# Re-timed software pipeline of a two-layer graph kernel in raw Bass: new look-ahead and look-behind distances, new per-slot order on the GpSimd and Scalar queues, and a drain that alternates PSUM bank pairs

A Trainium2 kernel in raw Bass, reviewed for correctness before it was run.

## The reference

~~~python
import numpy as np
import jax
import jax.numpy as jnp
def _softmax(x, axis=-1):
    return jax.nn.softmax(x, axis=axis)
def _gelu(x):
    return jax.nn.gelu(x, approximate=True)
def _silu(x):
    return jax.nn.silu(x)
def _sigmoid(x):
    return jax.nn.sigmoid(x)
def _layernorm(x, axis=-1, eps=1e-5):
    m = jnp.mean(x, axis=axis, keepdims=True)
    v = jnp.var(x, axis=axis, keepdims=True)
    return (x - m) / jnp.sqrt(v + eps)
def _scatter_add(tgt, idx, src, axis=0):
    return tgt.at[idx].add(src)
def _segment_sum(src, seg, n):
    return jax.ops.segment_sum(src, seg, n)
kernel_name = 'mk_adj_preln_d2_adj_512_28f7ba'
def setup_inputs(seed: int = 0):
    np.random.seed(seed)
    _w = jnp.asarray
    def _rec_inputs():
        import jax
        import jax.numpy as jnp
        _gk = jax.random.key(seed)
        x = -0.001547 + 1.001 * jax.random.normal(jax.random.fold_in(_gk, 1), (128, 128, 512), jnp.float32)
        _w = (1.0 + jnp.arange(128, dtype=jnp.float32)) ** -0.5
        _w = _w / _w.mean()
        _pij = jnp.clip(0.125 * _w[:, None] * _w[None, :], 0.0, 1.0)
        _a = jax.random.uniform(jax.random.fold_in(_gk, 2), (128, 128)) < _pij
        _a = jnp.logical_or(_a, jnp.swapaxes(_a, -1, -2))
        _a = jnp.logical_or(_a, jnp.eye(128, dtype=bool))
        _af = _a.astype(jnp.float32)
        _af = _af * jax.random.uniform(jax.random.fold_in(_gk, 3), (128, 128), jnp.float32, 0.05, 0.237401)
        adj = _af
        return x, adj
    x, adj = _rec_inputs()
    def _L0_gnn_setup():
        import jax, jax.numpy as jnp
        import numpy as np
        key = jax.random.key(seed)
        k1, k2, k3, k4 = jax.random.split(key, 4)
        B, D, N = (4, 128, 512)
        scale = 1.0 / np.sqrt(2 * D)
        x = jax.random.normal(k1, (B, D, N), dtype=jnp.float32)
        W1 = jax.random.normal(k2, (D, D), dtype=jnp.float32) * scale
        W2 = jax.random.normal(k3, (D, D), dtype=jnp.float32) * scale
        b = jax.random.normal(k4, (D,), dtype=jnp.float32) * scale
        return {'x': x, 'W1': W1, 'W2': W2, 'b': b}
    _L0_gnn_all = _L0_gnn_setup()
    _L0_gnn_in = {k: v for k, v in _L0_gnn_all.items() if k in ('b', )}
    del _L0_gnn_all
    def _L1_gnn_setup():
        import jax, jax.numpy as jnp
        import numpy as np
        B, N, D = (4, 2048, 512)
        H, HD = (8, 64)
        key = jax.random.key(seed)
        ks = jax.random.split(key, 6)
        x = jax.random.normal(ks[0], (B, N, D), dtype=jnp.float32)
        adj = (jax.random.uniform(ks[1], (N, N)) < 0.1).astype(jnp.float32)
        adj = jnp.maximum(adj, jnp.eye(N, dtype=jnp.float32))
        s = 0.02
        Wq = jax.random.normal(ks[2], (D, H * HD), dtype=jnp.float32) * s
        Wk = jax.random.normal(ks[3], (D, H * HD), dtype=jnp.float32) * s
        Wv = jax.random.normal(ks[4], (D, H * HD), dtype=jnp.float32) * s
        bq = jnp.zeros((H * HD,), dtype=jnp.float32)
        bk = jnp.zeros((H * HD,), dtype=jnp.float32)
        bv = jnp.zeros((H * HD,), dtype=jnp.float32)
        return {'x': x, 'adj': adj, 'Wq': Wq, 'bq': bq, 'Wk': Wk, 'bk': bk, 'Wv': Wv, 'bv': bv}
    _L1_gnn_all = _L1_gnn_setup()
    _L1_gnn_in = {k: v for k, v in _L1_gnn_all.items() if k in ('Wq', 'bq', 'Wk', 'bk', 'Wv', 'bv', )}
    del _L1_gnn_all
    return {
        "x": x,
        "adj": adj,
        "L0_gnn_b": _L0_gnn_in["b"],
        "L1_gnn_Wq": _L1_gnn_in["Wq"],
        "L1_gnn_bq": _L1_gnn_in["bq"],
        "L1_gnn_Wk": _L1_gnn_in["Wk"],
        "L1_gnn_bk": _L1_gnn_in["bk"],
        "L1_gnn_Wv": _L1_gnn_in["Wv"],
        "L1_gnn_bv": _L1_gnn_in["bv"],
    }
def reference(x, adj, L0_gnn_b, L1_gnn_Wq, L1_gnn_bq, L1_gnn_Wk, L1_gnn_bk, L1_gnn_Wv, L1_gnn_bv):
    import jax
    import jax.numpy as jnp
    def _L0_gnn_ref(x, W1, W2, b):
        import jax, jax.numpy as jnp
        import numpy as np
        A = jnp.einsum('od,bdn->bon', W1, x)
        C = jnp.einsum('od,bdn->bon', W2, x) + b[None, :, None]
        pre = A[:, :, None, :] + (C - A)[:, :, :, None]
        out = jnp.max(jax.nn.relu(pre), axis=-1)
        return out
    def _L1_gnn_ref(x, adj, Wq, bq, Wk, bk, Wv, bv):
        import jax, jax.numpy as jnp
        import numpy as np
        B, N, D = (4, 2048, 512)
        H, HD = (8, 64)
        b, n, _ = x.shape
        q = (x @ Wq + bq).reshape(b, n, H, HD)
        k = (x @ Wk + bk).reshape(b, n, H, HD)
        v = (x @ Wv + bv).reshape(b, n, H, HD)
        scores = jnp.einsum('bihd,bjhd->bhij', q, k) / jnp.sqrt(jnp.float32(HD))
        mask = jnp.where(adj == 0, jnp.float32(-1000000000.0), jnp.float32(0.0))
        scores = scores + mask[None, None, :, :]
        weights = jax.nn.softmax(scores, axis=-1)
        out = jnp.einsum('bhij,bjhd->bihd', weights, v)
        return out.reshape(b, n, H * HD)
    h = jnp.maximum(_layernorm(x, axis=-1), 0.0)
    x = x + _L0_gnn_ref(h, adj, adj, L0_gnn_b)
    h = jnp.maximum(_layernorm(x, axis=-1), 0.0)
    x = x + _L1_gnn_ref(h, adj, L1_gnn_Wq, L1_gnn_bq, L1_gnn_Wk, L1_gnn_bk, L1_gnn_Wv, L1_gnn_bv)
    return x
_drawn_inputs = setup_inputs
def setup_inputs(seed=0):
    import zlib
    import numpy as np
    out = dict(_drawn_inputs(seed))
    spreads = {'L1_gnn_bq': (0.0, 0.8), 'L1_gnn_bk': (0.0, 0.8), 'L1_gnn_bv': (0.0, 0.302)}
    factors = {'L0_gnn_b': 3.242, 'L1_gnn_Wq': 8.0, 'L1_gnn_Wk': 8.0}
    for name, (base, spread) in spreads.items():
        noise = np.random.default_rng([zlib.crc32(name.encode()), seed]).standard_normal(out[name].shape)
        drawn = base * np.exp(spread * noise) if base else spread * noise
        out[name] = jnp.asarray(drawn.astype(out[name].dtype))
    for name, factor in factors.items():
        out[name] = (out[name] * factor).astype(out[name].dtype)
    return out
~~~

## The kernel before

This version passed the check below.

~~~python
from contextlib import ExitStack
import numpy as np
import concourse.bass as bass
from concourse import mybir
ALU = mybir.AluOpType
ACT = mybir.ActivationFunctionType
F32 = mybir.dt.float32
F16 = mybir.dt.float16
U32 = mybir.dt.uint32
AX = mybir.AxisListType
P = 128
H, HD = 8, 64
GROUP = 4
RING = 8
H_SCALE = 2.0 ** 11
W_SCALE = 2.0 ** 14
P_SCALE = 2.0 ** -21
BIAS_SHARE = 2.0 ** -8
EXP_BITS = 0x7F800000
NORM_AHEAD, PREP_AHEAD, ATTN_BEHIND = 6, 4, 4
LOAD_AHEAD, X1_AHEAD, OUT_BEHIND = 8, 3, 5
def graph_layers(nc, x, adj, b0, wq, bq, wk, bk, wv, bv, out):
    B, N, D = x.shape
    assert N == P and D == H * HD and B % (2 * GROUP) == 0
    KC = D // P
    VW = HD + 1
    VP = HD + 2
    with ExitStack() as ctx:
        def sb(name, shape, dt=F32):
            return ctx.enter_context(nc.sbuf_tensor(name, shape, dt))
        def ps(name, shape, dt=F32):
            return ctx.enter_context(nc.psum_tensor(name, shape, dt))
        def sem(name):
            return ctx.enter_context(nc.semaphore(name))
        ident = sb("ident", [P, P])
        ident16 = sb("ident16", [P, P], F16)
        ones = sb("ones", [P, P])
        adj_sb = sb("adj_sb", [P, P])
        mask8 = sb("mask8", [P, P])
        adjT = sb("adjT", [P, 2, P], F16)
        w_raw = sb("w_raw", [P, 3, KC, D])
        w16 = sb("w16", [P, 3, 2, KC, D], F16)
        bqk = sb("bqk", [P, 2, KC])
        b0_col = sb("b0_col", [P, 1])
        bv_rows = sb("bv_rows", [P, D])
        peak = sb("peak", [P, 4])
        peak_all = sb("peak_all", [P, 4])
        peak_min = sb("peak_min", [P, 4])
        pow2 = sb("pow2", [P, 4])
        pow2_inv = sb("pow2_inv", [P, 4])
        pow2_inv15 = sb("pow2_inv15", [P, 4])
        pow2_invx = sb("pow2_invx", [P, 4])
        up = sb("up", [P, 4])
        down = sb("down", [P, 4])
        undo = sb("undo", [P, 3])
        redo = sb("redo", [P, 2])
        score_scale = sb("score_scale", [P, 1])
        bqk_peak = sb("bqk_peak", [P, 2])
        w_peak = sb("w_peak", [P, 2])
        bqk_up = sb("bqk_up", [P, 2, KC])
        minus_half = sb("minus_half", [P, 1])
        eps = sb("eps", [P, 1])
        plus_minus = sb("plus_minus", [P, 2])
        x_in = sb("x_in", [P, RING, D])
        xbv = sb("xbv", [P, D])
        x1 = sb("x1", [P, RING, D])
        y = sb("y", [P, 2, D])
        stats = sb("stats", [P, 2, 6])
        mean_var = sb("mean_var", [P, 2, 2])
        var_eps = sb("var_eps", [P, 2, 1])
        inv_std = sb("inv_std", [P, 2, 1])
        h_mul = sb("h_mul", [P, 2, 2])
        h_add = sb("h_add", [P, 2, 1])
        h32 = sb("h32", [P, 2, D])
        h16 = sb("h16", [P, 4, 2, D], F16)
        hT = sb("hT", [P, 2, 2, KC, GROUP, P], F16)
        a_max = sb("a_max", [P, RING, 1])
        c_col = sb("c_col", [P, RING, 1])
        qk32 = sb("qk32", [P, 2, GROUP * P])
        qkT = sb("qkT", [P, 2, 2, 2, KC, GROUP, P], F16)
        v16 = sb("v16", [P, 2, 2, GROUP, H, VP], F16)
        masked = sb("masked", [P, H, P])
        row_max = sb("row_max", [P, H])
        shifted = sb("shifted", [P, H, P])
        probs = sb("probs", [P, H, P])
        probsT = sb("probsT", [P, 2, H, P], F16)
        inv_sum = sb("inv_sum", [P, 2, H // 2])
        out_scale = sb("out_scale", [P, 2, H // 2])
        attn = sb("attn", [P, 2, D])
        ring = ps("ring", [P, 4, 512])
        sc = ps("sc", [P, 2, 512])
        o_ps = ps("o_ps", [P, 2, 512])
        o_view = o_ps[:, :, 0:H // 2 * VW].rearrange("p t (h e) -> p t h e", e=VW)
        x_loaded = [sem(f"x_loaded{i}") for i in range(RING)]
        y_stored = [sem(f"y_stored{i}") for i in range(2)]
        adj_loaded, w_loaded, bias_loaded = sem("adj_loaded"), sem("w_loaded"), sem("bias_loaded")
        ident_step, pool_const = sem("ident_step"), sem("pool_const")
        peak_done, peak_all_done, scale_step, scale_done = sem("peak_done"), sem("peak_all_done"), sem("scale_step"), sem("scale_done")
        mask_done, adjT_ready, heads_done, rests_done = sem("mask_done"), sem("adjT_ready"), sem("heads_done"), sem("rests_done")
        bn_done, mv_done, norm_step, norm_done = sem("bn_done"), sem("mv_done"), sem("norm_step"), sem("norm_done")
        h32_done, h_head_done, h_rest_done = sem("h32_done"), sem("h_head_done"), sem("h_rest_done")
        t_ready, t_evac = sem("t_ready"), sem("t_evac")
        a_ready, a_evac = sem("a_ready"), sem("a_evac")
        qk_ready, qk_evac, qk_head_done, qk_rest_done = sem("qk_ready"), sem("qk_evac"), sem("qk_head_done"), sem("qk_rest_done")
        v_ready, v_head_done, v_evac = sem("v_ready"), sem("v_head_done"), sem("v_evac")
        s_ready, masked_done, max_done, shifted_done, probs_done = (
            sem("s_ready"), sem("masked_done"), sem("max_done"), sem("shifted_done"), sem("probs_done"))
        pt_ready, pt_head_done, pt_evac = sem("pt_ready"), sem("pt_head_done"), sem("pt_evac")
        o_ready, inv_sum_done, out_scale_done, o_evac = sem("o_ready"), sem("inv_sum_done"), sem("out_scale_done"), sem("o_evac")
        c_done, xc_done, x1_done, y_done = sem("c_done"), sem("xc_done"), sem("x1_done"), sem("y_done")
        def wait(eng, s, count):
            if not isinstance(count, int) or count > 0:
                eng.wait_ge(s, count)
        def in_range(base, k):
            return not isinstance(base, int) or 0 <= base + k < B
        def ring_place(k, i):
            return (5 * k + i) % 4
        def qk_place(k, u, part):
            return qkT[:, k // GROUP % 2, part, u // KC, u % KC, :, :].rearrange("p g n -> p (g n)")
        def slots(eng, slot):
            for k in range(RING):
                slot(0, k)
            with eng.Fori(RING, B - 2 * RING + 1, RING) as base:
                for k in range(RING):
                    slot(base, k)
            for k in range(RING):
                slot(B - RING, k)
            for k in range(GROUP + 1):
                slot(B, k)
        block = ctx.enter_context(nc.Block())
        @block.sync
        def _(sp):
            def load(base, k):
                if in_range(base, k):
                    wait(sp, x1_done, base + k - RING + 1)
                    sp.dma_start(x_in[:, k % RING, :], x[base + k, :, :]).then_inc(x_loaded[k % RING], 16)
            def store(base, k):
                if in_range(base, k):
                    sp.wait_ge(y_done, base + k + 1)
                    sp.dma_start(out[base + k, :, :], y[:, k % 2, :]).then_inc(y_stored[k % 2], 16)
            load(0, 0)
            sp.dma_start(adj_sb[:, :], adj).then_inc(adj_loaded, 16)
            load(0, 1)
            for j, w in enumerate((wq, wk, wv)):
                sp.dma_start(w_raw[:, j, :, :], w.rearrange("(c p) n -> p c n", p=P)).then_inc(w_loaded, 16)
            sp.dma_start(b0_col[:, :], b0.rearrange("(p a) -> p a", a=1)).then_inc(bias_loaded, 16)
            sp.dma_start(bqk[:, 0, :], bq.rearrange("(c p) -> p c", p=P), allow_slow_non_contiguous=True).then_inc(bias_loaded, 16)
            sp.dma_start(bqk[:, 1, :], bk.rearrange("(c p) -> p c", p=P), allow_slow_non_contiguous=True).then_inc(bias_loaded, 16)
            sp.dma_start(bv_rows[:, :], bv.partition_broadcast(P)).then_inc(bias_loaded, 16)
            for k in range(2, LOAD_AHEAD):
                load(0, k)
            def slot(base, k):
                store(base, k - OUT_BEHIND)
                load(base, k + LOAD_AHEAD)
            slots(sp, slot)
            for k in range(2):
                sp.wait_ge(y_stored[k], 16 * (B // 2))
        @block.gpsimd
        def _(pool):
            pool.memset(ident[:, :], 0.0).then_inc(ident_step, 1)
            pool.memset(minus_half[:, :], -0.5).then_inc(pool_const, 1)
            pool.memset(eps[:, :], 1e-5).then_inc(pool_const, 1)
            pool.memset(plus_minus[:, 0:1], H_SCALE).then_inc(pool_const, 1)
            pool.memset(plus_minus[:, 1:2], -H_SCALE).then_inc(pool_const, 1)
            pool.wait_ge(ident_step, 1)
            pool.affine_select(out=ident[:, :], in_=ident[:, :], compare_op=ALU.not_equal, fill=1.0, base=0,
                               pattern=[[-1, P]], channel_multiplier=1).then_inc(ident_step, 1)
            pool.wait_ge(ident_step, 2)
            pool.tensor_copy(ident16[:, :], ident[:, :]).then_inc(pool_const, 1)
            pool.wait_ge(pool_const, 4)
            def norm_scales(base, k):
                if in_range(base, k):
                    r = k % 2
                    m = base + k
                    pool.wait_ge(mv_done, m + 1)
                    pool.tensor_tensor(var_eps[:, r, :], mean_var[:, r, 1:2], eps[:, :], ALU.add).then_inc(norm_step, 1)
                    pool.wait_ge(norm_step, 3 * m + 1)
                    pool.tensor_tensor(inv_std[:, r, :], var_eps[:, r, :], minus_half[:, :],
                                       ALU.pow).then_inc(norm_step, 1)
                    pool.wait_ge(norm_step, 3 * m + 2)
                    wait(pool, h_head_done, m - 1)
                    wait(pool, h32_done, m - 1)
                    pool.tensor_tensor(h_mul[:, r, :], inv_std[:, r, :].to_broadcast([P, 2]), plus_minus[:, :],
                                       ALU.mult).then_inc(norm_step, 1)
                    pool.wait_ge(norm_step, 3 * m + 3)
                    pool.tensor_tensor(h_add[:, r, :], mean_var[:, r, 0:1], h_mul[:, r, 1:2],
                                       ALU.mult).then_inc(norm_done, 1)
            def rest(base, k):
                if in_range(base, k):
                    pool.wait_ge(h32_done, base + k + 1)
                    pool.wait_ge(h_head_done, base + k + 1)
                    wait(pool, a_ready, base + k - 3)
                    pool.tensor_tensor(h16[:, k % 4, 1, :], h32[:, k % 2, :], h16[:, k % 4, 0, :],
                                       ALU.subtract).then_inc(h_rest_done, 1)
            def finish(base, k):
                if in_range(base, k):
                    m = base + k
                    pool.wait_ge(o_evac, m + 1)
                    pool.wait_ge(x1_done, m + 1)
                    wait(pool, y_stored[k % 2], (m - k % 2) * 8)
                    pool.tensor_tensor(y[:, k % 2, :], attn[:, k % 2, :], x1[:, k % RING, :],
                                       ALU.add).then_inc(y_done, 1)
            def add_c(base, k):
                if in_range(base, k):
                    m = base + k
                    wait(pool, y_done, m - RING + 1)
                    wait(pool, x1_done, m)
                    pool.tensor_tensor(xbv[:, :], x_in[:, k % RING, :], bv_rows[:, :], ALU.add).then_inc(xc_done, 1)
                    pool.wait_ge(xc_done, m + 1)
                    pool.wait_ge(c_done, m + 1)
                    pool.tensor_tensor(x1[:, k % RING, :], xbv[:, :],
                                       c_col[:, k % RING, :].to_broadcast([P, D]), ALU.add).then_inc(x1_done, 1)
            def qk_rest(base, k, u):
                if in_range(base, k):
                    count = 2 * (base + k) + u % 2 + 1
                    pool.wait_ge(qk_evac, count)
                    pool.wait_ge(qk_head_done, count)
                    pool.tensor_tensor(qk_place(k, u, 1), qk32[:, u % 2, :], qk_place(k, u, 0),
                                       ALU.subtract).then_inc(qk_rest_done, 1)
            norm_scales(0, 0)
            pool.wait_ge(peak_done, 6)
            pool.partition_all_reduce(peak_all[:, :], peak[:, :], P, bass.bass_isa.ReduceOp.max).then_inc(peak_all_done, 1)
            for k in range(NORM_AHEAD):
                if k:
                    norm_scales(0, k)
                rest(0, k)
            pool.wait_ge(bias_loaded, 64)
            for k in range(X1_AHEAD):
                add_c(0, k)
            def slot(base, k):
                u = 2 * (k % GROUP)
                finish(base, k - OUT_BEHIND)
                add_c(base, k + X1_AHEAD)
                norm_scales(base, k + NORM_AHEAD)
                qk_rest(base, k, u)
                qk_rest(base, k, u + 1)
                rest(base, k + NORM_AHEAD)
            slots(pool, slot)
        @block.scalar
        def _(act):
            def normalise(base, k):
                if in_range(base, k):
                    m = base + k
                    act.wait_ge(norm_done, m + 1)
                    wait(act, h_rest_done, m - 1)
                    wait(act, a_ready, m - 3)
                    args = dict(scale=h_mul[:, k % 2, 0:1], bias=h_add[:, k % 2, :])
                    nc.scalar.activation(h32[:, k % 2, :], x_in[:, k % RING, :], ACT.Relu, **args).then_inc(h32_done, 1)
                    nc.scalar.activation(h16[:, k % 4, 0, :], x_in[:, k % RING, :], ACT.Relu, **args).then_inc(h_head_done, 1)
            def qk_out(base, k, u):
                if in_range(base, k):
                    count = 2 * (base + k) + u % 2 + 1
                    act.wait_ge(qk_ready, count)
                    place = ring[:, ring_place(k, 1 + u % 2), :]
                    bias = bqk_up[:, u // KC, u % KC:u % KC + 1]
                    nc.scalar.activation(qk_place(k, u, 0), place, ACT.Identity, scale=P_SCALE, bias=bias).then_inc(qk_head_done, 1)
                    wait(act, qk_rest_done, count - 2)
                    nc.scalar.activation(qk32[:, u % 2, :], place, ACT.Identity, scale=P_SCALE, bias=bias).then_inc(qk_evac, 1)
            def v_head(base, k):
                if in_range(base, k):
                    act.wait_ge(v_ready, base + k + 1)
                    nc.scalar.activation(v16[:, 0, k // GROUP % 2, k % GROUP, :, 0:HD],
                                         ring[:, ring_place(k, 4), :].rearrange("p (h d) -> p h d", d=HD),
                                         ACT.Copy, scale=P_SCALE).then_inc(v_head_done, 1)
            def exps(base, k):
                if in_range(base, k):
                    m = base + k
                    act.wait_ge(shifted_done, m + 1)
                    wait(act, pt_ready, m)
                    nc.scalar.activation(probs[:, :, :], shifted[:, :, :], ACT.Exp, scale=HD ** -0.5).then_inc(probs_done, 1)
            def probs_head(base, k):
                if in_range(base, k):
                    m = base + k
                    act.wait_ge(pt_ready, m + 1)
                    wait(act, o_ready, m)
                    nc.scalar.activation(probsT[:, 0, :, :].rearrange("p h n -> p (h n)"),
                                         sc[:, :, :].rearrange("p t n -> p (t n)"), ACT.Copy).then_inc(pt_head_done, 1)
            def c_of(base, k):
                if in_range(base, k):
                    m = base + k
                    act.wait_ge(a_evac, m + 1)
                    wait(act, x1_done, m - RING + 1)
                    nc.scalar.activation(c_col[:, k % RING, :], a_max[:, k % RING, :], ACT.Relu, scale=down[:, 3:4],
                                         bias=b0_col[:, :]).then_inc(c_done, 1)
            normalise(0, 0)
            act.wait_ge(scale_done, 2)
            act.wait_ge(adjT_ready, 1)
            nc.scalar.activation(adjT[:, 0, :], ring[:, 0, 0:P], ACT.Identity, scale=up[:, 3:4]).then_inc(heads_done, 1)
            for j in range(3):
                nc.scalar.activation(w16[:, j, 0, :, :], w_raw[:, j, :, :], ACT.Identity, scale=up[:, j:j + 1]).then_inc(heads_done, 1)
            for k in range(1, NORM_AHEAD):
                normalise(0, k)
            act.wait_ge(bias_loaded, 64)
            act.wait_ge(scale_done, 6)
            for k in range(X1_AHEAD):
                c_of(0, k)
            def slot(base, k):
                u = 2 * (k % GROUP)
                v_head(base, k - 1)
                c_of(base, k + X1_AHEAD)
                qk_out(base, k, u)
                exps(base, k - ATTN_BEHIND)
                qk_out(base, k, u + 1)
                probs_head(base, k - ATTN_BEHIND)
                normalise(base, k + NORM_AHEAD)
            slots(act, slot)
        @block.vector
        def _(dve):
            def stats_of(base, k):
                if in_range(base, k):
                    m = base + k
                    dve.wait_ge(x_loaded[k % RING], 16 * 1 + (m - k % RING) * 2)
                    nc.vector.bn_stats(stats[:, k % 2, :], x_in[:, k % RING, :]).then_inc(bn_done, 1)
            def moments_wait(base, k):
                if in_range(base, k):
                    dve.wait_ge(bn_done, base + k + 1)
                    wait(dve, norm_done, base + k - 1)
            def moments_of(base, k):
                if in_range(base, k):
                    nc.vector.bn_aggr(mean_var[:, k % 2, :], stats[:, k % 2, :]).then_inc(mv_done, 1)
            def transpose_out(base, k, place):
                if in_range(base, k):
                    m = base + k
                    dve.wait_ge(t_ready, m + 1)
                    nc.vector.tensor_copy(
                        hT[:, k // GROUP % 2, :, :, k % GROUP, :].rearrange("p s c n -> p (s c) n"),
                        ring[:, place, :].bitcast(F16).rearrange("p (s n) -> p s n", n=P)).then_inc(t_evac, 1)
            def adjacency_out(base, k, place):
                if in_range(base, k):
                    m = base + k
                    dve.wait_ge(a_ready, m + 1)
                    wait(dve, c_done, m - RING + 1)
                    nc.vector.tensor_reduce(a_max[:, k % RING, :], ring[:, place, :], AX.X, ALU.max).then_inc(a_evac, 1)
            def v_rest(base, k):
                if in_range(base, k):
                    dve.wait_ge(v_head_done, base + k + 1)
                    nc.vector.scalar_tensor_tensor(
                        v16[:, 1, k // GROUP % 2, k % GROUP, :, 0:HD],
                        ring[:, ring_place(k, 4), :].rearrange("p (h d) -> p h d", d=HD), P_SCALE,
                        v16[:, 0, k // GROUP % 2, k % GROUP, :, 0:HD], ALU.mult, ALU.subtract).then_inc(v_evac, 1)
            def probs_rest(base, k):
                if in_range(base, k):
                    dve.wait_ge(pt_head_done, base + k + 1)
                    nc.vector.tensor_tensor(probsT[:, 1, :, :].rearrange("p h n -> p (h n)"),
                                            sc[:, :, :].rearrange("p t n -> p (t n)"),
                                            probsT[:, 0, :, :].rearrange("p h n -> p (h n)"), ALU.subtract).then_inc(pt_evac, 1)
            def softmax_shift(base, k):
                if in_range(base, k):
                    m = base + k
                    dve.wait_ge(s_ready, m + 1)
                    nc.vector.scalar_tensor_tensor(masked[:, :, :], sc[:, :, :].rearrange("p t (h n) -> p (t h) n", n=P),
                                                   score_scale[:, :], mask8[:, :].unsqueeze(1).to_broadcast([P, H, P]),
                                                   ALU.mult, ALU.add).then_inc(masked_done, 1)
                    dve.wait_ge(masked_done, m + 1)
                    nc.vector.tensor_reduce(row_max[:, :], masked[:, :, :], AX.X, ALU.max).then_inc(max_done, 1)
                    dve.wait_ge(max_done, m + 1)
                    wait(dve, probs_done, m)
                    nc.vector.tensor_tensor(shifted[:, :, :], masked[:, :, :],
                                            row_max[:, :].unsqueeze(2).to_broadcast([P, H, P]), ALU.subtract).then_inc(shifted_done, 1)
            def attention_out(base, k):
                if in_range(base, k):
                    m = base + k
                    dve.wait_ge(o_ready, m + 1)
                    nc.vector.reciprocal(inv_sum[:, :, :], o_view[:, :, :, HD]).then_inc(inv_sum_done, 1)
                    dve.wait_ge(inv_sum_done, m + 1)
                    nc.vector.tensor_scalar(out_scale[:, :, :], inv_sum[:, :, :], undo[:, 2:3], None,
                                            ALU.mult).then_inc(out_scale_done, 1)
                    dve.wait_ge(out_scale_done, m + 1)
                    wait(dve, y_done, m - 1)
                    nc.vector.tensor_tensor(attn[:, k % 2, :].rearrange("p (t h d) -> p t h d", t=2, d=HD),
                                            o_view[:, :, :, 0:HD],
                                            out_scale[:, :, :].unsqueeze(3).to_broadcast([P, 2, H // 2, HD]),
                                            ALU.mult).then_inc(o_evac, 1)
            stats_of(0, 0)
            moments_wait(0, 0)
            moments_of(0, 0)
            dve.wait_ge(adj_loaded, 16)
            nc.vector.tensor_reduce(peak[:, 3:4], adj_sb[:, :], AX.X, ALU.max, apply_absolute_value=True).then_inc(peak_done, 1)
            nc.vector.tensor_scalar(mask8[:, :], adj_sb[:, :], 0.0, -8e9, ALU.is_equal, ALU.mult).then_inc(mask_done, 1)
            nc.vector.memset(v16[:, 0, :, :, :, HD:VW].rearrange("p a g h e -> p (a g h) e"), 1.0).then_inc(mask_done, 1)
            dve.wait_ge(w_loaded, 48)
            for j in range(3):
                nc.vector.tensor_reduce(w_peak[:, j:j + 1] if j < 2 else peak[:, 2:3],
                                        w_raw[:, j, :, :].rearrange("p c n -> p (c n)"), AX.X, ALU.max,
                                        apply_absolute_value=True).then_inc(peak_done, 1)
            dve.wait_ge(bias_loaded, 64)
            nc.vector.tensor_reduce(bqk_peak[:, :], bqk[:, :, :], AX.X, ALU.max, apply_absolute_value=True).then_inc(peak_done, 1)
            dve.wait_ge(peak_done, 5)
            nc.vector.scalar_tensor_tensor(peak[:, 0:2], bqk_peak[:, :], BIAS_SHARE, w_peak[:, :], ALU.mult, ALU.max).then_inc(peak_done, 1)
            dve.wait_ge(peak_all_done, 1)
            nc.vector.tensor_scalar(peak_min[:, :], peak_all[:, :], 2.0 ** -40, None, ALU.max).then_inc(scale_step, 1)
            dve.wait_ge(scale_step, 1)
            nc.vector.tensor_scalar(pow2[:, :].bitcast(U32), peak_min[:, :].bitcast(U32), EXP_BITS, None,
                                    ALU.bitwise_and).then_inc(scale_step, 1)
            dve.wait_ge(scale_step, 2)
            nc.vector.reciprocal(pow2_inv[:, :], pow2[:, :]).then_inc(scale_step, 1)
            dve.wait_ge(scale_step, 3)
            nc.vector.tensor_scalar(pow2_inv15[:, :], pow2_inv[:, :], 1.5, None, ALU.mult).then_inc(scale_step, 1)
            dve.wait_ge(scale_step, 4)
            nc.vector.tensor_scalar(pow2_invx[:, :].bitcast(U32), pow2_inv15[:, :].bitcast(U32), EXP_BITS, None,
                                    ALU.bitwise_and).then_inc(scale_step, 1)
            dve.wait_ge(scale_step, 5)
            nc.vector.tensor_scalar(up[:, :], pow2_invx[:, :], W_SCALE, None, ALU.mult).then_inc(scale_done, 1)
            nc.vector.tensor_scalar(down[:, :], pow2[:, :], 1.0 / (W_SCALE * H_SCALE), None, ALU.mult).then_inc(scale_done, 1)
            dve.wait_ge(scale_done, 2)
            nc.vector.tensor_scalar(undo[:, :], down[:, 0:3], 1.0 / P_SCALE, None, ALU.mult).then_inc(scale_done, 1)
            nc.vector.tensor_scalar(redo[:, :], up[:, 0:2], H_SCALE * P_SCALE, None, ALU.mult).then_inc(scale_done, 1)
            dve.wait_ge(scale_done, 4)
            nc.vector.tensor_tensor(score_scale[:, :], undo[:, 0:1], undo[:, 1:2], ALU.mult).then_inc(scale_done, 1)
            nc.vector.tensor_tensor(bqk_up[:, :, :], bqk[:, :, :], redo[:, :].unsqueeze(2).to_broadcast([P, 2, KC]),
                                    ALU.mult).then_inc(scale_done, 1)
            dve.wait_ge(heads_done, 1)
            nc.vector.scalar_tensor_tensor(adjT[:, 1, :], ring[:, 0, 0:P], up[:, 3:4], adjT[:, 0, :],
                                           ALU.mult, ALU.subtract).then_inc(rests_done, 1)
            for k in range(1, GROUP):
                stats_of(0, k)
                moments_wait(0, k)
                moments_of(0, k)
            for j in range(3):
                dve.wait_ge(heads_done, j + 2)
                nc.vector.scalar_tensor_tensor(w16[:, j, 1, :, :].rearrange("p c n -> p (c n)"),
                                               w_raw[:, j, :, :].rearrange("p c n -> p (c n)"), up[:, j:j + 1],
                                               w16[:, j, 0, :, :].rearrange("p c n -> p (c n)"),
                                               ALU.mult, ALU.subtract).then_inc(rests_done, 1)
            for k in range(GROUP, NORM_AHEAD):
                stats_of(0, k)
                moments_wait(0, k)
                moments_of(0, k)
            for k in range(PREP_AHEAD):
                transpose_out(0, k, 2 * k % 4)
                adjacency_out(0, k, (2 * k + 1) % 4)
            dve.wait_ge(mask_done, 2)
            dve.wait_ge(scale_done, 6)
            def slot(base, k):
                transpose_out(base, k + PREP_AHEAD, ring_place(k, 0))
                softmax_shift(base, k - ATTN_BEHIND)
                v_rest(base, k - 1)
                attention_out(base, k - OUT_BEHIND)
                stats_of(base, k + NORM_AHEAD)
                moments_wait(base, k + NORM_AHEAD)
                adjacency_out(base, k + PREP_AHEAD, ring_place(k, 3))
                moments_of(base, k + NORM_AHEAD)
                probs_rest(base, k - ATTN_BEHIND)
            slots(dve, slot)
        @block.tensor
        def _(pe):
            PAIRS = ((0, 0), (0, 1), (1, 0))
            def transposes(base, k, place):
                if in_range(base, k):
                    pe.wait_ge(h_rest_done, base + k + 1)
                    t = ring[:, place, :].bitcast(F16)
                    for s in range(2):
                        for c in range(KC):
                            i = s * KC + c
                            last = nc.tensor.transpose(t[:, i * P:(i + 1) * P], h16[:, k % 4, s, c * P:(c + 1) * P], ident16[:, :])
                    last.then_inc(t_ready, 1)
            def adjacency(base, k, place):
                if in_range(base, k):
                    for i, (s, t) in enumerate(PAIRS):
                        last = nc.tensor.matmul(ring[:, place, :], adjT[:, s, :], h16[:, k % 4, t, :],
                                                start=(i == 0), stop=(i == 2))
                    last.then_inc(a_ready, 1)
            def qk_chunk(base, k, u, place):
                if in_range(base, k):
                    j, col = u // KC, u % KC
                    for c in range(KC):
                        for i, (s, t) in enumerate(PAIRS):
                            last = nc.tensor.matmul(ring[:, place, :], w16[:, j, s, c, col * P:(col + 1) * P],
                                                    hT[:, k // GROUP % 2, t, c, :, :].rearrange("p g n -> p (g n)"),
                                                    start=(c == 0 and i == 0), stop=(c == KC - 1 and i == 2))
                    last.then_inc(qk_ready, 1)
            def v_rows(base, k, place):
                if in_range(base, k):
                    for c in range(KC):
                        for i, (s, t) in enumerate(PAIRS):
                            last = nc.tensor.matmul(ring[:, place, :], hT[:, k // GROUP % 2, s, c, k % GROUP, :],
                                                    w16[:, 2, t, c, :], start=(c == 0 and i == 0),
                                                    stop=(c == KC - 1 and i == 2))
                    last.then_inc(v_ready, 1)
            def scores(base, k, groups_done):
                if in_range(base, k):
                    m = base + k
                    pe.wait_ge(qk_rest_done, groups_done)
                    wait(pe, pt_evac, m)
                    for c in range(KC):
                        for i, (s, t) in enumerate(PAIRS):
                            for half in range(2):
                                rows = slice(half * HD, half * HD + HD)
                                last = nc.tensor.matmul(sc[:, half, c * P:(c + 1) * P],
                                                        qkT[rows, k // GROUP % 2, s, 0, c, k % GROUP, :],
                                                        qkT[rows, k // GROUP % 2, t, 1, c, k % GROUP, :],
                                                        start=(i == 0), stop=(i == 2))
                    last.then_inc(s_ready, 1)
            def probs_transposed(base, k):
                if in_range(base, k):
                    pe.wait_ge(probs_done, base + k + 1)
                    for i in range(H):
                        last = nc.tensor.transpose(sc[:, i // 4, i % 4 * P:(i % 4 + 1) * P], probs[:, i, :], ident[:, :])
                    last.then_inc(pt_ready, 1)
            def probs_times_v(base, k):
                if in_range(base, k):
                    m = base + k
                    pe.wait_ge(pt_evac, m + 1)
                    pe.wait_ge(v_evac, m + 1)
                    wait(pe, o_evac, m)
                    for h in range(H):
                        for i, (s, t) in enumerate(PAIRS):
                            w = HD if t else VW
                            last = nc.tensor.matmul(o_view[:, h // 4, h % 4, 0:w], probsT[:, s, h % 2 * 4 + h // 2, :],
                                                    v16[:, t, k // GROUP % 2, k % GROUP, h, 0:w],
                                                    start=(i == 0), stop=(i == 2))
                    last.then_inc(o_ready, 1)
            pe.wait_ge(ident_step, 2)
            pe.wait_ge(adj_loaded, 16)
            nc.tensor.transpose(ring[:, 0, 0:P], adj_sb[:, :], ident[:, :]).then_inc(adjT_ready, 1)
            pe.wait_ge(rests_done, 1)
            pe.wait_ge(pool_const, 5)
            for k in range(PREP_AHEAD):
                if k >= 2:
                    pe.wait_ge(t_evac, k - 1)
                    pe.wait_ge(a_evac, k - 1)
                transposes(0, k, 2 * k % 4)
                adjacency(0, k, (2 * k + 1) % 4)
            pe.wait_ge(rests_done, 4)
            def slot(base, k):
                n = base + k
                u = 2 * (k % GROUP)
                if isinstance(base, int) and n == 0:
                    pe.wait_ge(t_evac, PREP_AHEAD)
                    pe.wait_ge(a_evac, PREP_AHEAD)
                if in_range(base, k + PREP_AHEAD):
                    wait(pe, qk_evac, 2 * n - 1)
                transposes(base, k + PREP_AHEAD, ring_place(k, 0))
                scores(base, k - ATTN_BEHIND, 2 * (n - k % GROUP))
                if in_range(base, k):
                    if k % GROUP == 0:
                        pe.wait_ge(t_evac, n + GROUP)
                    wait(pe, qk_evac, 2 * n)
                qk_chunk(base, k, u, ring_place(k, 1))
                if in_range(base, k):
                    pe.wait_ge(a_evac, n + PREP_AHEAD if not isinstance(base, int) else min(n + PREP_AHEAD, B))
                qk_chunk(base, k, u + 1, ring_place(k, 2))
                probs_transposed(base, k - ATTN_BEHIND)
                if in_range(base, k + PREP_AHEAD):
                    wait(pe, v_evac, n)
                adjacency(base, k + PREP_AHEAD, ring_place(k, 3))
                if in_range(base, k):
                    wait(pe, t_evac, n + PREP_AHEAD + 1 if not isinstance(base, int) else min(n + PREP_AHEAD + 1, B))
                    wait(pe, qk_evac, 2 * n - 1)
                v_rows(base, k, ring_place(k, 4))
                probs_times_v(base, k - ATTN_BEHIND)
            slots(pe, slot)
_INS = ["x", "adj", "L0_gnn_b", "L1_gnn_Wq", "L1_gnn_bq", "L1_gnn_Wk", "L1_gnn_bk", "L1_gnn_Wv", "L1_gnn_bv"]
def kernel(**inputs):
    import concourse.bacc as _bacc
    from concourse.bass_utils import run_bass_kernel_spmd as _run
    nc = _bacc.Bacc("TRN2", target_bir_lowering=False, num_devices=1)
    arrays, args = {}, []
    for name in _INS:
        a = np.ascontiguousarray(inputs[name])
        arrays[f"in_{name}"] = a
        args.append(nc.dram_tensor(f"in_{name}", a.shape, mybir.dt.from_np(a.dtype), kind="ExternalInput").ap())
    out = nc.dram_tensor("out_x", inputs["x"].shape, F32, kind="ExternalOutput").ap()
    graph_layers(nc, *args, out)
    r = _run(nc, [arrays], core_ids=[0])
    return r.results[0]["out_x"]
~~~

## The change

The change gives the moments step its own distance, `MOMENTS_AHEAD`, and runs attention one slot later, so that each engine's inputs are ready a slot before they are needed. On GpSimd and ScalarE the work that TensorE waits for (`rest`, `normalise`, the first `qk_rest`) moves to the front of the slot. The trailing slots are replaced by an explicit tail. There the last five graphs alternate between `sc` and the first two banks of `ring`, so one graph's scores overlap the previous graph's softmax.

~~~diff
--- before.py
+++ after.py
@@ -16,10 +16,10 @@
 W_SCALE = 2.0 ** 14
 P_SCALE = 2.0 ** -21
 BIAS_SHARE = 2.0 ** -8
 EXP_BITS = 0x7F800000
-NORM_AHEAD, PREP_AHEAD, ATTN_BEHIND = 6, 4, 4
-LOAD_AHEAD, X1_AHEAD, OUT_BEHIND = 8, 3, 5
+LOAD_AHEAD, MOMENTS_AHEAD, NORM_AHEAD, PREP_AHEAD, X1_AHEAD = 8, 6, 5, 4, 2
+ATTN_BEHIND, OUT_BEHIND = 5, 6
 def graph_layers(nc, x, adj, b0, wq, bq, wk, bk, wv, bv, out):
     B, N, D = x.shape
     assert N == P and D == H * HD and B % (2 * GROUP) == 0
     KC = D // P
@@ -116,18 +116,18 @@
         def ring_place(k, i):
             return (5 * k + i) % 4
         def qk_place(k, u, part):
             return qkT[:, k // GROUP % 2, part, u // KC, u % KC, :, :].rearrange("p g n -> p (g n)")
+        TAIL = [(B, k) for k in range(-ATTN_BEHIND, 0)]
+        pairs_of_banks = (sc, ring)
         def slots(eng, slot):
             for k in range(RING):
                 slot(0, k)
             with eng.Fori(RING, B - 2 * RING + 1, RING) as base:
                 for k in range(RING):
                     slot(base, k)
             for k in range(RING):
                 slot(B - RING, k)
-            for k in range(GROUP + 1):
-                slot(B, k)
         block = ctx.enter_context(nc.Block())
         @block.sync
         def _(sp):
             def load(base, k):
@@ -152,8 +152,10 @@
             def slot(base, k):
                 store(base, k - OUT_BEHIND)
                 load(base, k + LOAD_AHEAD)
             slots(sp, slot)
+            for k in range(-OUT_BEHIND, 0):
+                store(B, k)
             for k in range(2):
                 sp.wait_ge(y_stored[k], 16 * (B // 2))
         @block.gpsimd
         def _(pool):
@@ -219,24 +221,27 @@
                                        ALU.subtract).then_inc(qk_rest_done, 1)
             norm_scales(0, 0)
             pool.wait_ge(peak_done, 6)
             pool.partition_all_reduce(peak_all[:, :], peak[:, :], P, bass.bass_isa.ReduceOp.max).then_inc(peak_all_done, 1)
-            for k in range(NORM_AHEAD):
+            for k in range(MOMENTS_AHEAD):
                 if k:
                     norm_scales(0, k)
-                rest(0, k)
+                if k < NORM_AHEAD:
+                    rest(0, k)
             pool.wait_ge(bias_loaded, 64)
             for k in range(X1_AHEAD):
                 add_c(0, k)
             def slot(base, k):
                 u = 2 * (k % GROUP)
+                add_c(base, k + X1_AHEAD)
+                rest(base, k + NORM_AHEAD)
+                qk_rest(base, k, u)
                 finish(base, k - OUT_BEHIND)
-                add_c(base, k + X1_AHEAD)
-                norm_scales(base, k + NORM_AHEAD)
-                qk_rest(base, k, u)
+                norm_scales(base, k + MOMENTS_AHEAD)
                 qk_rest(base, k, u + 1)
-                rest(base, k + NORM_AHEAD)
             slots(pool, slot)
+            for k in range(-OUT_BEHIND, 0):
+                finish(B, k)
         @block.scalar
         def _(act):
             def normalise(base, k):
                 if in_range(base, k):
@@ -267,15 +272,15 @@
                     m = base + k
                     act.wait_ge(shifted_done, m + 1)
                     wait(act, pt_ready, m)
                     nc.scalar.activation(probs[:, :, :], shifted[:, :, :], ACT.Exp, scale=HD ** -0.5).then_inc(probs_done, 1)
-            def probs_head(base, k):
+            def probs_head(base, k, banks=sc):
                 if in_range(base, k):
                     m = base + k
                     act.wait_ge(pt_ready, m + 1)
                     wait(act, o_ready, m)
                     nc.scalar.activation(probsT[:, 0, :, :].rearrange("p h n -> p (h n)"),
-                                         sc[:, :, :].rearrange("p t n -> p (t n)"), ACT.Copy).then_inc(pt_head_done, 1)
+                                         banks[:, 0:2, :].rearrange("p t n -> p (t n)"), ACT.Copy).then_inc(pt_head_done, 1)
             def c_of(base, k):
                 if in_range(base, k):
                     m = base + k
                     act.wait_ge(a_evac, m + 1)
@@ -297,14 +302,20 @@
             def slot(base, k):
                 u = 2 * (k % GROUP)
                 v_head(base, k - 1)
                 c_of(base, k + X1_AHEAD)
+                normalise(base, k + NORM_AHEAD)
                 qk_out(base, k, u)
                 exps(base, k - ATTN_BEHIND)
                 qk_out(base, k, u + 1)
                 probs_head(base, k - ATTN_BEHIND)
-                normalise(base, k + NORM_AHEAD)
             slots(act, slot)
+            v_head(B, -1)
+            exps(*TAIL[0])
+            for i, graph in enumerate(TAIL):
+                probs_head(*graph, pairs_of_banks[i % 2])
+                if i + 1 < len(TAIL):
+                    exps(*TAIL[i + 1])
         @block.vector
         def _(dve):
             def stats_of(base, k):
                 if in_range(base, k):
@@ -337,19 +348,19 @@
                     nc.vector.scalar_tensor_tensor(
                         v16[:, 1, k // GROUP % 2, k % GROUP, :, 0:HD],
                         ring[:, ring_place(k, 4), :].rearrange("p (h d) -> p h d", d=HD), P_SCALE,
                         v16[:, 0, k // GROUP % 2, k % GROUP, :, 0:HD], ALU.mult, ALU.subtract).then_inc(v_evac, 1)
-            def probs_rest(base, k):
+            def probs_rest(base, k, banks=sc):
                 if in_range(base, k):
                     dve.wait_ge(pt_head_done, base + k + 1)
                     nc.vector.tensor_tensor(probsT[:, 1, :, :].rearrange("p h n -> p (h n)"),
-                                            sc[:, :, :].rearrange("p t n -> p (t n)"),
+                                            banks[:, 0:2, :].rearrange("p t n -> p (t n)"),
                                             probsT[:, 0, :, :].rearrange("p h n -> p (h n)"), ALU.subtract).then_inc(pt_evac, 1)
-            def softmax_shift(base, k):
+            def softmax_shift(base, k, banks=sc):
                 if in_range(base, k):
                     m = base + k
                     dve.wait_ge(s_ready, m + 1)
-                    nc.vector.scalar_tensor_tensor(masked[:, :, :], sc[:, :, :].rearrange("p t (h n) -> p (t h) n", n=P),
+                    nc.vector.scalar_tensor_tensor(masked[:, :, :], banks[:, 0:2, :].rearrange("p t (h n) -> p (t h) n", n=P),
                                                    score_scale[:, :], mask8[:, :].unsqueeze(1).to_broadcast([P, H, P]),
                                                    ALU.mult, ALU.add).then_inc(masked_done, 1)
                     dve.wait_ge(masked_done, m + 1)
                     nc.vector.tensor_reduce(row_max[:, :], masked[:, :, :], AX.X, ALU.max).then_inc(max_done, 1)
@@ -421,9 +432,9 @@
                 nc.vector.scalar_tensor_tensor(w16[:, j, 1, :, :].rearrange("p c n -> p (c n)"),
                                                w_raw[:, j, :, :].rearrange("p c n -> p (c n)"), up[:, j:j + 1],
                                                w16[:, j, 0, :, :].rearrange("p c n -> p (c n)"),
                                                ALU.mult, ALU.subtract).then_inc(rests_done, 1)
-            for k in range(GROUP, NORM_AHEAD):
+            for k in range(GROUP, MOMENTS_AHEAD):
                 stats_of(0, k)
                 moments_wait(0, k)
                 moments_of(0, k)
             for k in range(PREP_AHEAD):
@@ -435,14 +446,22 @@
                 transpose_out(base, k + PREP_AHEAD, ring_place(k, 0))
                 softmax_shift(base, k - ATTN_BEHIND)
                 v_rest(base, k - 1)
                 attention_out(base, k - OUT_BEHIND)
-                stats_of(base, k + NORM_AHEAD)
-                moments_wait(base, k + NORM_AHEAD)
+                stats_of(base, k + MOMENTS_AHEAD)
+                moments_wait(base, k + MOMENTS_AHEAD)
                 adjacency_out(base, k + PREP_AHEAD, ring_place(k, 3))
-                moments_of(base, k + NORM_AHEAD)
+                moments_of(base, k + MOMENTS_AHEAD)
                 probs_rest(base, k - ATTN_BEHIND)
             slots(dve, slot)
+            v_rest(B, -1)
+            attention_out(B, -OUT_BEHIND)
+            softmax_shift(*TAIL[0], pairs_of_banks[0])
+            for i, graph in enumerate(TAIL):
+                if i + 1 < len(TAIL):
+                    softmax_shift(*TAIL[i + 1], pairs_of_banks[(i + 1) % 2])
+                probs_rest(*graph, pairs_of_banks[i % 2])
+                attention_out(*graph)
         @block.tensor
         def _(pe):
             PAIRS = ((0, 0), (0, 1), (1, 0))
             def transposes(base, k, place):
@@ -476,27 +495,28 @@
                             last = nc.tensor.matmul(ring[:, place, :], hT[:, k // GROUP % 2, s, c, k % GROUP, :],
                                                     w16[:, 2, t, c, :], start=(c == 0 and i == 0),
                                                     stop=(c == KC - 1 and i == 2))
                     last.then_inc(v_ready, 1)
-            def scores(base, k, groups_done):
-                if in_range(base, k):
-                    m = base + k
-                    pe.wait_ge(qk_rest_done, groups_done)
-                    wait(pe, pt_evac, m)
+            def scores(base, k, banks=sc, in_tail=False):
+                if in_range(base, k):
+                    m = base + k
+                    pe.wait_ge(qk_rest_done, 2 * (m - k % GROUP + GROUP))
+                    if not in_tail:
+                        wait(pe, pt_evac, m)
                     for c in range(KC):
                         for i, (s, t) in enumerate(PAIRS):
                             for half in range(2):
                                 rows = slice(half * HD, half * HD + HD)
-                                last = nc.tensor.matmul(sc[:, half, c * P:(c + 1) * P],
+                                last = nc.tensor.matmul(banks[:, half, c * P:(c + 1) * P],
                                                         qkT[rows, k // GROUP % 2, s, 0, c, k % GROUP, :],
                                                         qkT[rows, k // GROUP % 2, t, 1, c, k % GROUP, :],
                                                         start=(i == 0), stop=(i == 2))
                     last.then_inc(s_ready, 1)
-            def probs_transposed(base, k):
+            def probs_transposed(base, k, banks=sc):
                 if in_range(base, k):
                     pe.wait_ge(probs_done, base + k + 1)
                     for i in range(H):
-                        last = nc.tensor.transpose(sc[:, i // 4, i % 4 * P:(i % 4 + 1) * P], probs[:, i, :], ident[:, :])
+                        last = nc.tensor.transpose(banks[:, i // 4, i % 4 * P:(i % 4 + 1) * P], probs[:, i, :], ident[:, :])
                     last.then_inc(pt_ready, 1)
             def probs_times_v(base, k):
                 if in_range(base, k):
                     m = base + k
@@ -530,9 +550,9 @@
                     pe.wait_ge(a_evac, PREP_AHEAD)
                 if in_range(base, k + PREP_AHEAD):
                     wait(pe, qk_evac, 2 * n - 1)
                 transposes(base, k + PREP_AHEAD, ring_place(k, 0))
-                scores(base, k - ATTN_BEHIND, 2 * (n - k % GROUP))
+                scores(base, k - ATTN_BEHIND)
                 if in_range(base, k):
                     if k % GROUP == 0:
                         pe.wait_ge(t_evac, n + GROUP)
                     wait(pe, qk_evac, 2 * n)
@@ -549,8 +569,20 @@
                     wait(pe, qk_evac, 2 * n - 1)
                 v_rows(base, k, ring_place(k, 4))
                 probs_times_v(base, k - ATTN_BEHIND)
             slots(pe, slot)
+            scores(*TAIL[0])
+            pe.wait_ge(v_evac, B)
+            pe.wait_ge(qk_evac, 2 * B)
+            pe.wait_ge(t_evac, B)
+            pe.wait_ge(a_evac, B)
+            for i, (base, k) in enumerate(TAIL):
+                if i + 1 < len(TAIL):
+                    if i:
+                        pe.wait_ge(pt_evac, base + k)
+                    scores(*TAIL[i + 1], pairs_of_banks[(i + 1) % 2], in_tail=True)
+                probs_transposed(base, k, pairs_of_banks[i % 2])
+                probs_times_v(base, k)
 _INS = ["x", "adj", "L0_gnn_b", "L1_gnn_Wq", "L1_gnn_bq", "L1_gnn_Wk", "L1_gnn_bk", "L1_gnn_Wv", "L1_gnn_bv"]
 def kernel(**inputs):
     import concourse.bacc as _bacc
     from concourse.bass_utils import run_bass_kernel_spmd as _run
~~~

## The check

The check is the build for the chip, then a run in the instruction-level simulator with its race detector on. The run must end, and the outputs must be finite and agree with the reference within bounds. The ways it can end:

A. it passes
B. a data race: two accesses to the same memory (SBUF, PSUM or DRAM) that nothing orders, a PSUM bank conflict among them
C. a semaphore race: a wait that different increments can meet, or an increment or clear that is not ordered with a wait and can change what the wait sees
D. deadlock or hang: instructions wait on each other for ever, whether the build finds the cycle, the simulator stops, or the run times out
E. NaN or inf turns up in an output or on the way
F. wrong values: finite, but they differ from the reference by more than the check allows
G. a read of memory that was never written or still holds another tile's data, or an access out of bounds
H. the build refuses the kernel: no space, an operand or instruction that the hardware rules do not allow, or a check of the builder such as low-precision accumulation
I. the chip stops the program with an error

## The review, before the run

Figures use B = 128, with n the slot and m the graph.

**GpSimd order and the `x1` ring (least trusted place).** `x1` has `RING` = 8 slots. `add_c(m)` writes `x1[m % 8]`, so it must follow `finish(m - 8)`, the last reader of that slot. The guard is `wait(pool, y_done, m - RING + 1)`. Only `finish` increments `y_done`, and it runs on the same GpSimd queue.

- Before: `X1_AHEAD` = 3 and `OUT_BEHIND` = 5. Slot n ran `finish(n - 5)` and then `add_c(n + 3)`, which needs `y_done` ≥ n - 4. The `finish` just ahead of it on the queue supplied that count.
- After: `X1_AHEAD` = 2 and `OUT_BEHIND` = 6. The distances still add up to 8, so there is no spare slot. `add_c(n + 2)` needs `y_done` ≥ n - 5, which is `finish(n - 6)` of the same slot.
- The new slot body opens with `add_c(base, k + X1_AHEAD)`. `finish(base, k - OUT_BEHIND)` comes three calls later.

With numbers: in slots 0 to 5 `add_c` handles graphs 2 to 7, the count m - 7 is at most 0, and `wait` emits nothing. `finish` handles graphs -6 to -1, which `in_range` drops, so `y_done` stays 0. In slot 6 `add_c(0, 8)` emits `wait_ge(y_done, 1)`. The first `finish` that exists, `finish(0, 0)`, is later in that slot on the same in-order queue. GpSimd waits for its own later instruction.

No other engine increments `y_done`. SP stops in `store(0, 0)` on `y_done` ≥ 1. ScalarE stops at slot 7 in `normalise(12)`, which needs `norm_done` 13 from GpSimd's slot 6. TensorE stops at slot 7 in `transposes(11)`, which needs `h_rest_done` 12 from `rest(11)`. VectorE then starves. This happens in the unrolled first eight slots, before the `Fori`.

**Other waits before that point.**
- `normalise(n + 5)` needs `norm_done` n + 6 and `h_rest_done` n + 4, from GpSimd slots n - 1 and n - 2. Safe.
- `rest(n + 5)` needs this slot's `normalise`, which now precedes `qk_out` on ScalarE. No cycle.
- `norm_scales(n + 6)` overwrites `h_mul` after `h32_done` and `h_head_done` reach n + 5. Both counts come from `normalise(n + 4)`, one slot earlier. Safe.
- The prologue runs six moments and norms, five normalises and rests, and two `c_of`/`add_c`. The slots continue at 6, 5 and 2, so no graph is skipped or repeated.
- `load(n + 8)` waits for `x1_done` n + 1. That follows `rest(n)`, hence the ScalarE and VectorE readers of `x_in`.

**qkT and v16 with attention five behind.** `scores(4g + 3)` now falls in slot 4g + 8, the slot where group g + 2 starts refilling the same half of `qkT`. TensorE issues `scores` before `qk_chunk`, and `qk_out` waits for `qk_ready`, so the overwrite is ordered. The new count `2 * (m - k % GROUP + GROUP)` equals 8g + 8, the whole group. `v16` is refilled eight graphs later, after `probs_times_v` at slot m + 5.

**PSUM ring in the slots.** The `ring_place` rotation and its evacuation waits are unchanged. Each bank's previous user is at least four places back and is covered.

**Tail.** Graphs 123 to 127 alternate `sc` and `ring[:, 0:2]`. The first use of `ring` follows full waits on `v_evac`, `qk_evac`, `t_evac` and `a_evac`. Later reuse waits for `pt_evac` at `base + k`, which means the graph two back in the same banks is evacuated. `masked`, `probs` and `probsT` keep their guards. `attention_out(B, -OUT_BEHIND)` handles graph 122, and the `finish` and `store` tails handle 122 to 127. This part looks sound, but execution never reaches it.

**Shapes, build, numerics.** The new bank slices have the old shapes, no allocation changes, and the arithmetic is unchanged.

The queue order on GpSimd closes the question: the wait in slot 6 has no possible earlier increment.

A 2%, B 1%, C 1%, D 94%, E 0%, F 1%, G 0%, H 1%, I 0%.

Forecast: D

## The result

The version deadlocked.

~~~text
DeadlockException: Deadlock detected!
simulate(): machine quiescent with 24 timeline(s) still parked — deadlock:
  core 0 I-1314: parked on SemWait { wait: SyncWait { sync_type: semaphore, id: 126, ant_name: Some("norm_done"), wait_mode: sem_ge_imm, wait_value: Some(13), wait_reg: None }, receive_overhead_ns: 4 }
  core 0 I-2012: parked on SemWait { wait: SyncWait { sync_type: semaphore, id: 130, ant_name: Some("t_ready"), wait_mode: sem_ge_imm, wait_value: Some(12), wait_reg: None }, receive_overhead_ns: 7 }
  core 0 I-2014: parked on DeviceAcquire { device: Engine { engine: DVE, component: WAIT_STAGE }, role: OTHER, parts: DeviceParts { mask: 65535, mode: 0 } }
  core 0 I-2016: parked on DeviceAcquire { device: Engine { engine: DVE, component: WAIT_STAGE }, role: OTHER, parts: DeviceParts { mask: 65535, mode: 0 } }
  core 0 I-2018: parked on DeviceAcquire { device: Engine { engine: DVE, component: WAIT_STAGE }, role: OTHER, parts: DeviceParts { mask: 65535, mode: 0 } }
  core 0 I-3144: parked on DeviceAcquire { device: Engine { engine: PE, component: WAIT_STAGE }, role: OTHER, parts: DeviceParts { mask: 65535, mode: 0 } }
  core 0 I-3144: parked on SemWait { wait: SyncWait { sync_type: semaphore, id: 129, ant_name: Some("h_rest_done"), wait_mode: sem_ge_imm, wait_value: Some(12), wait_reg: None }, receive_overhead_ns: 29 }
  core 0 I-3145: parked on DeviceAcquire { device: Engine { engine: PE, component: WAIT_STAGE }, role: OTHER, parts: DeviceParts { mask: 65535, mode: 0 } }
  core 0 I-3146: parked on DeviceAcquire { device: Engine { engine: PE, component: WAIT_STAGE }, role: OTHER, parts: DeviceParts { mask: 65535, mode: 0 } }
  core 0 I-3147: parked on DeviceAcquire { device: Engine { engine: PE, component: WAIT_STAGE }, role: OTHER, parts: DeviceParts { mask: 65535, mode: 0 } }
  core 0 I-3148: parked on DeviceAcquire { device: Engine { engine: PE, component: WAIT_STAGE }, role: OTHER, parts: DeviceParts { mask: 65535, mode: 0 } }
  core 0 I-3149: parked on DeviceAcquire { device: Engine { engine: PE, component: WAIT_STAGE }, role: OTHER, parts: DeviceParts { mask: 65535, mode: 0 } }
  core 0 I-3150: parked on DeviceAcquire { device: Engine { engine: PE, component: WAIT_STAGE }, role: OTHER, parts: DeviceParts { mask: 65535, mode: 0 } }
  core 0 I-3151: parked on DeviceAcquire { device: Engine { engine: PE, component: WAIT_STAGE }, role: OTHER, parts: DeviceParts { mask: 65535, mode: 0 } }
[cut]
~~~

## The repair

A later version passed the same check. Against the failing version:

~~~diff
--- before.py
+++ after.py
@@ -17,7 +17,7 @@
 P_SCALE = 2.0 ** -21
 BIAS_SHARE = 2.0 ** -8
 EXP_BITS = 0x7F800000
-LOAD_AHEAD, MOMENTS_AHEAD, NORM_AHEAD, PREP_AHEAD, X1_AHEAD = 8, 6, 5, 4, 2
+LOAD_AHEAD, MOMENTS_AHEAD, NORM_AHEAD, PREP_AHEAD, X1_AHEAD = 8, 6, 5, 4, 1
 ATTN_BEHIND, OUT_BEHIND = 5, 6
 def graph_layers(nc, x, adj, b0, wq, bq, wk, bk, wv, bv, out):
     B, N, D = x.shape
@@ -358,6 +358,7 @@
             def softmax_shift(base, k, banks=sc):
                 if in_range(base, k):
                     m = base + k
+                    wait(dve, shifted_done, m)
                     dve.wait_ge(s_ready, m + 1)
                     nc.vector.scalar_tensor_tensor(masked[:, :, :], banks[:, 0:2, :].rearrange("p t (h n) -> p (t h) n", n=P),
                                                    score_scale[:, :], mask8[:, :].unsqueeze(1).to_broadcast([P, H, P]),
~~~

## Which parts matter

Each of these was run through the same check:

- only the part of the repair at lines 20 to 20 (from `LOAD_AHEAD, MOMENTS_AHEAD, NORM_AHEAD, PREP_AHEAD, X1_AHEAD = 8, 6, 5,`) of the failing version: failed with a data race ("RaceCondition: Single-core race (core 0) / WRITE(masked) without proper synchronization with prior op READ(masked) which is DVE instruction #1527, but this WRITE is only synchronized with DVE instructions through #1526. / Prior Instruction I-2510 : DVE TensorTensor wait:S[probs_done]>=123 out=[dt.float32@shifted_set:[[1024, 128], [1, 1024]]] in=[dt.float32@masked_set:[[1024, 128], [1, 1024]], dt.float32@row_max_set:[[8, 128], [1, 8], [0, 128]]] op=AluOpType.subtract  update:S[shifted_done]++1")
- only the part of the repair at lines 361 to 361 (from `dve.wait_ge(s_ready, m + 1)`) of the failing version: deadlocked, as before

## Why

**The cycle.** `x1` has `RING` = 8 slots, so `add_c(m)` overwrites the slot that `finish(m - 8)` reads. `add_c` guards this with `wait(pool, y_done, m - RING + 1)`. Only `finish` increments `y_done`, and both run on the GpSimd queue.

The failing version sets `X1_AHEAD` = 2 and `OUT_BEHIND` = 6, which add up to 8. Slot n therefore runs `add_c(n + 2)`, which needs `y_done` ≥ n - 5. That count is supplied by `finish(n - 6)` of the same slot.

In code order, the new slot body calls `add_c`, `rest`, `qk_rest`, and then `finish(base, k - OUT_BEHIND)`. The waiter stands first and the only holder stands after it. The version before also had a sum of 8 (3 and 5), but called `finish` first.

**Count.** In slots 0 to 5, `add_c` handles graphs 2 to 7. Its `y_done` value is at most 0, so no `y_done` wait is emitted. `finish` has no valid graph yet. In slot 6, `add_c` for graph 8 waits for `y_done` ≥ 1, and `finish` for graph 0 is behind it on the queue.

**Match with the tool's text.** Two GpSimd calls stuck behind that wait, and one VectorE call that starves in turn, account for the printed semaphore waits:
- `norm_scales` for graph 12 never runs, so `norm_done` stays at 12. In its slot 7, ScalarE's `normalise` waits for 13.
- `rest` for graph 11 never runs. In its slot 7, TensorE's `transposes` waits for `h_rest_done` 12.
- VectorE's `transpose_out` for graph 11 then waits for `t_ready` 12.

The remaining printed entries are parked on an engine's `WAIT_STAGE`. The printed part holds no GpSimd entry and no `y_done` wait. That end of the chain comes from the count above and from the repair.

**First line of the repair.** `X1_AHEAD` = 1 makes the sum 7. `add_c(n + 1)` then needs `y_done` ≥ n - 6, which `finish(n - 7)` supplied one slot earlier. In slot 7, graph 8 needs `finish` for graph 0, which ran in slot 6. The guard itself is unchanged, so this cures the cycle. The run with only this line no longer deadlocks.

**A second fault behind the first.** That same run fails with a data race on `masked`. The earlier read waits for `probs_done` ≥ 123, which is `wait(dve, probs_done, m)` with m = 123, or `TAIL[0]`. The next write of `masked` on the VectorE queue is the first instruction of `softmax_shift` for graph 124.

In the slots, `scores(m)` waits for `pt_evac` m. That comes from `probs_rest(m - 1)`, which follows the read of `masked` on VectorE, so `s_ready` ordered the read before the next write. The tail passes `in_tail=True`, which drops that wait, and `if i:` skips the replacement for the first overlapped graph. `s_ready` then says nothing about the read. VectorE's own wait on `max_done` covers only the reduction before it, which fits "only synchronized with DVE instructions through #1526".

`wait(dve, shifted_done, m)` holds the write until the previous subtraction has completed. This is a real ordering. It has nothing to do with the deadlock: alone, it deadlocks as before. Both lines are needed to pass.

**Not settled.** Calling `finish` before `add_c` with `X1_AHEAD` = 2 should also break the cycle (not run). For graphs 125 to 127, `scores` waits for a `pt_evac` increment queued after the earlier read of `masked`. Whether that alone would satisfy the detector was not run.

## On a chip

The deadlock would hang on a chip too: the code puts the only increment of `y_done` behind the wait on one queue, and the Trainium skill's "PSUM — Partial Sum Buffer" page calls the GpSimd queue strict FIFO. For the `masked` write-after-read, nothing shown measures whether a chip would corrupt data.

## The review in hindsight

The deciding step was to compare distances with queue order: "The distances still add up to 8, so there is no spare slot", followed by the observation that `add_c` now opens the slot. Counting to slot 6 gave a wait with no possible earlier increment. The review also predicted the stops at `norm_done` 13 and `h_rest_done` 12 that the tool printed.

There is one real flaw, in the tail paragraph: "`masked`, `probs` and `probsT` keep their guards." This holds for `probs` (`wait(act, pt_ready, m)`) and `probsT` (`wait(act, o_ready, m)`). It is false for `masked`, whose overwrite had no wait of its own in either version. One protection it had was the `pt_evac` wait inside `scores`, reached through `s_ready`, and `in_tail=True` removes that.

The diff showed it: `if not in_tail:` stands over `wait(pe, pt_evac, m)`, `if i:` skips the first replacement, and the tail calls `softmax_shift` twice in a row. The review checked that `pt_evac` wait only for reuse of the PSUM banks, and did not ask what else it ordered. The deadlock came first, so the forecast stood. Repairing the deadlock alone would have met the race.

## What to carry to other kernels

When look-ahead and look-behind distances add up to the ring size, the writer needs the reader's increment from the same slot. If both share an in-order queue, check their call order and count the first slot in which the wait value becomes positive. When a change drops or relaxes a wait, list every buffer that the wait ordered through other semaphores, not only the one it names. A deadlock stops the run before later code is reached, so a tail behind it still has to be traced separately.
